# A change to a kernel

A Trainium2 kernel in Tile. Each change is traced through the code before it is run; then its result is given, and at the end why.

## The inputs

From the reference program:

~~~python
kernel_name = 'mk_xattn_seq_d1_seqx_r2_d3dc25'
_drawn_inputs = setup_inputs
def setup_inputs(seed: int=0):
    np.random.seed(seed)
    _w = jnp.asarray
    def _rec_inputs():
        import jax
        import jax.numpy as jnp
        _rk = jax.random.key(seed)
        x = -0.0003929 + 0.9999 * jax.random.normal(jax.random.fold_in(_rk, 1), (8, 512, 1024), jnp.float32)
        _lenS = 512 - jax.random.randint(jax.random.fold_in(_rk, 7), (8,), 0, max(1, 512 // 4) + 1, jnp.int32)
        _lenS2 = 512 - jax.random.randint(jax.random.fold_in(_rk, 8), (8,), 0, max(1, 512 // 4) + 1, jnp.int32)
        _ctx_2048P = jax.random.normal(jax.random.fold_in(_rk, 11), (8, 16, 1024), jnp.float32)
        _ctx_2048c = jax.random.dirichlet(jax.random.fold_in(_rk, 511), 0.3 * jnp.ones((16,), jnp.float32), (8, 512))
        _ctx_2048t = jnp.einsum('bsk,bkd->bsd', _ctx_2048c, _ctx_2048P)
        _ctx_2048t = _ctx_2048t * jax.lax.rsqrt(jnp.mean(jnp.square(_ctx_2048t)) + 1e-12) * 0.953939
        ctx_2048 = 2.81802e-05 + 1.00001 * (_ctx_2048t + 0.3 * jax.random.normal(jax.random.fold_in(_rk, 611), (8, 512, 1024), jnp.float32))
        return (x, ctx_2048)
    x, ctx_2048 = _rec_inputs()
    def _L0_xattn_setup():
        import jax, jax.numpy as jnp
        import numpy as np
        B, C1, C2, N = (8, 512, 512, 1024)
        D = C2 // 8
        key = jax.random.key(seed)
        ks = jax.random.split(key, 8)
        s1 = 1.0 / np.sqrt(C1)
        s2 = 1.0 / np.sqrt(C2)
        return {'x1': jax.random.normal(ks[0], (B, C1, N), jnp.float32), 'x2': jax.random.normal(ks[1], (B, C2, N), jnp.float32), 'Wq': jax.random.uniform(ks[2], (D, C1), jnp.float32, -s1, s1), 'bq': jax.random.uniform(ks[3], (D,), jnp.float32, -s1, s1), 'Wk': jax.random.uniform(ks[4], (D, C2), jnp.float32, -s2, s2), 'bk': jax.random.uniform(ks[5], (D,), jnp.float32, -s2, s2), 'Wv': jax.random.uniform(ks[6], (C1, C2), jnp.float32, -s2, s2), 'bv': jax.random.uniform(ks[7], (C1,), jnp.float32, -s2, s2)}
    _L0_xattn_all = _L0_xattn_setup()
    _L0_xattn_in = {k: v for k, v in _L0_xattn_all.items() if k in ('Wq', 'bq', 'Wk', 'bk', 'Wv', 'bv')}
    del _L0_xattn_all
    return {'x': x, 'ctx_2048': ctx_2048, 'L0_xattn_Wq': _L0_xattn_in['Wq'], 'L0_xattn_bq': _L0_xattn_in['bq'], 'L0_xattn_Wk': _L0_xattn_in['Wk'], 'L0_xattn_bk': _L0_xattn_in['bk'], 'L0_xattn_Wv': _L0_xattn_in['Wv'], 'L0_xattn_bv': _L0_xattn_in['bv']}
def setup_inputs(seed=0):
    import zlib
    import numpy as np
    out = dict(_drawn_inputs(seed))
    spreads = {}
    factors = {'L0_xattn_bq': 2.746, 'L0_xattn_bk': 8.0}
    for name, (base, spread) in spreads.items():
        noise = np.random.default_rng([zlib.crc32(name.encode()), seed]).standard_normal(out[name].shape)
        drawn = base * np.exp(spread * noise) if base else spread * noise
        out[name] = jnp.asarray(drawn.astype(out[name].dtype))
    for name, factor in factors.items():
        out[name] = (out[name] * factor).astype(out[name].dtype)
    return out
~~~

## The kernel

This version passes the check below.

~~~python
from contextlib import ExitStack
import concourse.bass as bass
import concourse.tile as tile
from concourse import mybir
from concourse.bass import ts
from concourse.bass_isa import ReduceOp
from concourse._compat import with_exitstack
F32 = mybir.dt.float32
AF = mybir.ActivationFunctionType
ALU = mybir.AluOpType
@with_exitstack
def kernel_body(
    ctx: ExitStack,
    tc: tile.TileContext,
    x1: bass.AP,
    x2: bass.AP,
    x2T: bass.AP,
    wqk: bass.AP,
    bqk: bass.AP,
    wvT: bass.AP,
    bv: bass.AP,
    out: bass.AP,
):
    nc = tc.nc
    P = 128
    B, C, N = x1.shape
    D = wqk.shape[3]
    CT = C // P
    H = 512
    MH = N // P // 2
    WARM = 12
    lo, hi = slice(0, D), slice(D, 2 * D)
    const = ctx.enter_context(tc.tile_pool(name="const", bufs=1))
    sb = ctx.enter_context(tc.tile_pool(name="sb", bufs=1))
    dram = ctx.enter_context(
        tc.tile_pool(name="dram", bufs=2, space=bass.MemoryType.DRAM)
    )
    ps_s = ctx.enter_context(
        tc.tile_pool(name="ps_s", bufs=2, space=bass.MemoryType.PSUM)
    )
    ps_a = ctx.enter_context(
        tc.tile_pool(name="ps_a", bufs=1, space=bass.MemoryType.PSUM)
    )
    wqk_sb = const.tile([P, 2, CT, D], F32, name="wqk_sb")
    bqk_sb = const.tile([P, 2], F32, name="bqk_sb")
    wq_sb, wk_sb = wqk_sb[:, 0], wqk_sb[:, 1]
    bq_sb, bk_sb = bqk_sb[:, 0:1], bqk_sb[:, 1:2]
    bv_sb = const.tile([P, CT], F32, name="bv_sb")
    w = {
        k: const.tile([P, 2, C // 2], F32, name=f"w_{k}")
        for k in ("11", "12", "21", "22", "S1", "S2", "S4")
    }
    def load_values():
        for r in range(2):
            for k in range(2):
                nc.sync.dma_start(w[f"{r + 1}{k + 1}"], wvT[r, k])
    def left_sums(a, *ks):
        for k in ks:
            x, y, op = {
                "S1": ("21", "22", ALU.add),
                "S2": ("11", "S1", ALU.subtract),
                "S3": ("11", "21", ALU.subtract),
                "S4": ("12", "S2", ALU.add),
            }[k]
            nc.vector.tensor_tensor(a["21" if k == "S3" else k], a[x], a[y], op)
            if k == "S3":
                a["S3"] = a["21"]
    class Batch:
        def __init__(self, b):
            self.b = b
            self.a, self.e, self.t, self.y, self.o = {}, {}, {}, {}, {}
            self.mx, self.top, self.den, self.few, self.rden = {}, {}, {}, {}, {}
            self.tmp, self.bank = {}, {}
            self.inner = {}
    def load_x(s, x):
        s.x = sb.tile([P, CT, N], F32, tag="x", name=f"x_{s.b}_{x.tensor.name}")
        for c in range(CT):
            nc.sync.dma_start(s.x[:, c, :], x[s.b, ts(c, P), :])
    def load_a(s, *ks):
        for k in ks:
            s.a[k] = sb.tile(
                [P, MH, C // 2], F32, tag=f"a{k}", name=f"a{k}_{s.b}", bufs=1 + (k[0] == "2")
            )
            nc.sync.dma_start(s.a[k], x2T[s.b, int(k[0]) - 1, int(k[1]) - 1])
    def sum_a(s, *ks):
        for k in ks:
            if k != "S3":
                s.a[k] = sb.tile([P, MH, C // 2], F32, tag=f"a{k}", name=f"a{k}_{s.b}")
        left_sums(s.a, *ks)
    def project(s, nm, w_sb, bank=None):
        if bank:
            ps = ps_a.tile([P, H], F32, tag=bank, name=f"ps_{nm}_{s.b}")
        else:
            ps = ps_s.tile([P, 2, H], F32, tag="sc", name=f"ps_{nm}_{s.b}")[:, 0, :]
        for c in range(CT):
            for h, r in ((0, lo), (1, hi)):
                nc.tensor.matmul(
                    ps[r, :],
                    w_sb[:, c, :],
                    s.x[:, c, ts(h, H)],
                    start=(c == 0),
                    stop=(c == CT - 1),
                )
        return ps
    def queries(s):
        ps = project(s, "q", wq_sb)
        s.q = sb.tile([P, N], F32, tag="q", name=f"q_{s.b}", bufs=2)
        for h, r, o in ((0, lo, hi), (1, hi, lo)):
            nc.scalar.activation(
                s.q[r, ts(h, H)], ps[r, :], AF.Identity, bias=bq_sb[r, :]
            )
        for h, r, o in ((0, lo, hi), (1, hi, lo)):
            nc.scalar.dma_start(s.q[o, ts(h, H)], s.q[r, ts(h, H)])
    def keys(s, bank=None):
        ps = project(s, "k", wk_sb, bank)
        s.k = sb.tile([P, H], F32, tag="k", name=f"k_{s.b}", bufs=2)
        nc.scalar.activation(s.k, ps, AF.Identity, bias=bk_sb)
    def scores(s, h, i, bank=None):
        if i == 0:
            s.e[h] = sb.tile([P, 2, MH, H], F32, tag=f"e{h}", name=f"e_{s.b}_{h}")
        e = s.e[h]
        if bank:
            whole = None
            ps = [
                ps_a.tile([P, H], F32, tag=f"{bank}{g}", name=f"ps_s{bank}{g}_{s.b}_{h}_{i}")
                for g in range(2)
            ]
        else:
            whole = ps_s.tile([P, 2, H], F32, tag="sc", name=f"ps_s_{s.b}_{h}_{i}")
            ps = [whole[:, g, :] for g in range(2)]
        for g, r in ((0, lo), (1, hi)):
            nc.tensor.matmul(
                ps[g], s.k[r, ts(i, P)], s.q[r, ts(h, H)], start=True, stop=True
            )
        def copy():
            if bank:
                for g in range(2):
                    nc.scalar.copy(e[:, g, i, :], ps[g])
            else:
                nc.scalar.copy(e[:, :, i, :], whole)
        copy.ps = ps
        return copy
    def fold(s, h, i, kind, op):
        e = s.e[h]
        if i == 1:
            s.mx[h] = sb.tile([P, 2, H], F32, tag="fold", name=f"{kind}_{s.b}_{h}", bufs=2)
        f = s.mx[h]
        nc.vector.tensor_tensor(f, e[:, :, 0, :] if i == 1 else f, e[:, :, i, :], op)
    def fold_halves(s, h, op):
        f = s.mx[h]
        nc.vector.tensor_tensor(f[:, 0, :], f[:, 0, :], f[:, 1, :], op)
    def highest(s, h, halves=True):
        if halves:
            fold_halves(s, h, ALU.max)
        s.top[h] = sb.tile([P, H], F32, tag="top", name=f"top_{s.b}_{h}", bufs=2)
        nc.gpsimd.partition_all_reduce(s.top[h], s.mx[h][:, 0, :], P, ReduceOp.max)
    def total(s, h):
        fold_halves(s, h, ALU.add)
        s.den[h] = sb.tile([P, H], F32, tag="den", name=f"den_{s.b}_{h}", bufs=2)
        nc.gpsimd.partition_all_reduce(s.den[h], s.mx[h][:, 0, :], P, ReduceOp.add)
        s.few[h] = sb.tile([P, H // P], F32, tag="few", name=f"few_{s.b}_{h}", bufs=2)
        nc.gpsimd.dma_start(
            s.few[h], s.den[h][0:1, :].rearrange("o (p f) -> o p f", p=P)
        )
    def shares(s, h):
        nc.vector.reciprocal(s.few[h], s.few[h])
        row = dram.tile([1, H], F32, tag="row", name=f"row_{s.b}_{h}")
        nc.gpsimd.dma_start(row.rearrange("o (p f) -> (o p) f", p=P), s.few[h])
        s.rden[h] = s.den[h]
        nc.gpsimd.dma_start(s.rden[h], row.broadcast_to([P, H]))
    def first_exponentials(s, g, i):
        e = s.e[0][:, g, i, :]
        nc.vector.tensor_tensor(e, e, s.top[0], ALU.subtract)
        nc.scalar.activation(e, e, AF.Exp)
    def lower(s, h, i):
        e = s.e[h][:, :, i, :]
        top = s.top[h].unsqueeze(1).to_broadcast([P, 2, H])
        nc.vector.tensor_tensor(e, e, top, ALU.subtract)
    def exponential(s, h, i):
        e = s.e[h][:, :, i, :]
        nc.scalar.activation(e, e, AF.Exp)
    def exponentials(s, h, i):
        lower(s, h, i)
        exponential(s, h, i)
    def right_sums(t, k):
        x, y = {"T1": ("12", "11"), "T2": ("T1", "22"), "T3": ("22", "12"), "T4": ("21", "T2")}[k]
        nc.vector.tensor_tensor(t[k], t[x], t[y], ALU.add if k == "T4" else ALU.subtract)
    def open_t(s):
        for n in ("T1", "T2"):
            s.t[n] = sb.tile([P, MH, H], F32, tag=f"e{n}", name=f"e{n}_{s.b}")
        e0, e1 = s.e[0], s.e[1]
        s.t |= {"11": e0[:, 0], "12": e1[:, 0], "21": e0[:, 1], "22": e1[:, 1]}
        s.t["T3"] = s.t["12"]
    def sum_t4(s):
        s.t["T4"] = t4 = sb.tile([P, MH, H], F32, tag="eT4", name=f"eT4_{s.b}")
        if s.b < 2:
            sum_e(s, "T4")
            return
        for i in (0, 2):
            nc.scalar.copy(t4[:, i : i + 2, :], s.t["21"][:, i : i + 2, :])
        for i in (0, 2):
            nc.gpsimd.dma_start(t4[:, i : i + 2, :], s.t["T2"][:, i : i + 2, :], accum_op=ALU.add)
    def sum_e(s, *ks):
        for i in (0, 2):
            part = {n: v[:, i : i + 2, :] for n, v in s.t.items()}
            for k in ks:
                right_sums(part, k)
    def sum_y(s, k):
        if k == "T1":
            for n in ("T1", "T2", "T4"):
                s.y[n] = sb.tile([P, 2, H], F32, tag=f"y{n}", name=f"y{n}_{s.b}")
            s.y["T3"] = s.y["12"]
        right_sums(s.y, k)
    HALVES = left, right = slice(0, H // 2), slice(H // 2, H)
    MULT = {
        1: ("11", "11", "a", True),
        2: ("12", "21", "c", True),
        6: ("S2", "T2", "a", False),
        7: ("S3", "T3", "c", True),
        5: ("S1", "T1", "a", False),
        3: ("S4", "22", "a", False),
        4: ("22", "T4", "c", False),
    }
    def multiply(s, stage, i, left, right, n_k, last=False, hook=None):
        ka, kb, bank, opens = MULT[i]
        for j in range(2):
            if opens:
                s.bank[bank, j] = ps_a.tile(
                    [P, H], F32, tag=f"{bank}{j}", name=f"ps_{stage}{bank}{j}_{s.b}_{i}"
                )
            ps = s.bank[bank, j]
            for n in HALVES if last and j else (slice(0, H),):
                for k in range(n_k):
                    nc.tensor.matmul(
                        ps[:, n],
                        left[ka][:, k, ts(j, P)],
                        right[kb][:, k, n],
                        start=opens and k == 0,
                        stop=i in (2, 3, 4) and k == n_k - 1,
                        skip_group_check=True,
                    )
            if i in (1, 6, 5):
                if j == 0:
                    s.tmp[i] = sb.tile([P, 2, H], F32, tag=f"u{i}", name=f"u{stage}{i}_{s.b}")
                nc.scalar.copy(s.tmp[i][:, j, :], ps)
                if hook and j == 0:
                    hook()
    LEFT = (
        ("S1", "21", "22", ALU.add),
        ("S2", "11", "S1", ALU.subtract),
        ("S3", "11", "21", ALU.subtract),
        ("S4", "12", "S2", ALU.add),
    )
    RIGHT = (
        ("T1", "12", "11", ALU.subtract),
        ("T2", "T1", "22", ALU.subtract),
        ("T3", "22", "12", ALU.subtract),
        ("T4", "21", "T2", ALU.add),
    )
    def inner_left(s, i, x, tag):
        v = {f"{p + 1}{q + 1}": x[:, ts(q, MH // 2), ts(p, P)] for p in range(2) for q in range(2)}
        sums = sb.tile([P, 4, MH // 2, P], F32, tag=tag, name=f"aI{i}_{s.b}")
        for z, (k, x, y, op) in enumerate(LEFT):
            v[k] = sums[:, z]
            nc.vector.tensor_tensor(v[k], v[x], v[y], op)
        s.inner[i] = v
    def inner_right(s, i, x, *tags):
        v = {
            f"{q + 1}{r + 1}": x[:, ts(q, MH // 2), ts(r, H // 2)] for q in range(2) for r in range(2)
        }
        shape = [P, 4 // len(tags), MH // 2, H // 2]
        sums = [sb.tile(shape, F32, tag=t, name=f"eI{i}{t}_{s.b}") for t in tags]
        for z, (k, x, y, op) in enumerate(RIGHT):
            v[k] = sums[z // shape[1]][:, z % shape[1]]
            nc.vector.tensor_tensor(v[k], v[x], v[y], op)
        s.inner[i, "t"] = v
    def inner_product(s, i, z, ps, opens, *copies):
        ka, kb, _, _ = MULT[z]
        for k in range(MH // 2):
            nc.tensor.matmul(
                ps,
                s.inner[i][ka][:, k, :],
                s.inner[i, "t"][kb][:, k, :],
                start=opens and k == 0,
                stop=z in (2, 3, 4) and k == MH // 2 - 1,
                skip_group_check=True,
            )
        for copy in copies:
            nc.scalar.copy(copy, ps)
    def inner_bank(s, i, z):
        return ps_s.tile([P, 2, H], F32, tag="sc", name=f"ps_i{i}{z}_{s.b}")[:, 0, left]
    def multiply_2(s):
        chain = ps_a.tile([P, H // 2], F32, tag="c0", name=f"ps_i20_{s.b}")
        second = ps_a.tile([P, H // 2], F32, tag="c1", name=f"ps_i21_{s.b}")
        third = inner_bank(s, 2, 2)
        uv = sb.tile([P, 4, H // 2], F32, tag="i2", name=f"i2_{s.b}")
        u, v = uv[:, 0:2], uv[:, 2:4]
        for z, ps, opens, *copies in (
            (1, chain, True, v[:, 0, :]),
            (2, second, True),
            (6, chain, False, u[:, 0, :]),
            (7, third, True, v[:, 1, :]),
            (5, chain, False, u[:, 1, :]),
            (4, third, False),
            (3, chain, False),
        ):
            inner_product(s, 2, z, ps, opens, *copies)
        def evict():
            u0, u1 = s.tmp[1][:, 0, :], s.tmp[1][:, 1, :]
            s.y["11"] = y = sb.tile([P, 2, H], F32, tag="y11", name=f"y11_{s.b}")
            for out, x, z in (
                (u0[:, left], u0[:, left], v[:, 0, :]),
                (y[:, 0, left], second, u0[:, left]),
                (u1, u1, u.rearrange("p a n -> p (a n)")),
                (y[:, 1, right], v[:, 1, :], u1[:, right]),
                (y[:, 1, left], third, u1[:, left]),
                (y[:, 0, right], chain, u0[:, right]),
            ):
                nc.vector.tensor_tensor(out, x, z, ALU.add)
        return evict
    def multiply_onto(s, i, d_tag, v_tag, hooks={}):
        bank, opens = MULT[i][2:]
        if opens:
            for j in range(2):
                s.bank[bank, j] = ps_a.tile([P, H], F32, tag=f"{bank}{j}", name=f"ps_y{bank}{j}_{s.b}_{i}")
        b0, b1 = (s.bank[bank, j] for j in range(2))
        chain, third = inner_bank(s, i, 0), inner_bank(s, i, 2)
        d = sb.tile([P, 2, 2, H // 2], F32, tag=d_tag, name=f"d{i}_{s.b}", bufs=1 + (d_tag == "a21"))
        v = sb.tile([P, 2, H], F32, tag=v_tag, name=f"v{i}_{s.b}")[:, 0, left]
        steps = {
            1: (chain, True, d[:, 0, 0, :]),
            7: (third, True, v),
            6: (chain, False, d[:, 1, 0, :]),
            2: (b0[:, left], opens),
            5: (chain, False, d[:, 0, 1, :], d[:, 1, 1, :]),
            4: (b1[:, left], opens),
            3: (b0[:, right], False),
        }
        for z in (1, 2, 7, 6, 4, 5, 3) if opens else (1, 7, 6, 2, 5, 4, 3):
            inner_product(s, i, z, *steps[z])
            if z in hooks:
                hooks[z]()
        def complete():
            both = v.unsqueeze(1).to_broadcast([P, 2, H // 2])
            nc.vector.tensor_tensor(d[:, 1], d[:, 1], both, ALU.add)
        return d.rearrange("p j a n -> p j (a n)"), complete
    def multiply_4(s):
        d, complete = multiply_onto(s, 4, "u5" if s.b < B - 1 else "a21", "r")
        complete()
        for j in range(2):
            u6 = s.tmp[6][:, j, :]
            nc.vector.tensor_tensor(u6, u6, d[:, j, :], ALU.add)
    def multiply_7(s, hooks):
        d, complete = multiply_onto(s, 7, "i2", "y12", hooks)
        def add():
            complete()
            for k in (5, 6):
                nc.vector.tensor_tensor(s.tmp[k], s.tmp[k], d, ALU.add)
        return add
    def multiply_3(s, hooks):
        d, complete = multiply_onto(s, 3, "u1", "r", hooks)
        def evict():
            complete()
            s.y["12"] = y = sb.tile([P, 2, H], F32, tag="y12", name=f"y12_{s.b}")
            for j in (1, 0):
                nc.vector.tensor_tensor(y[:, j, :], s.bank["a", j], d[:, j, :], ALU.add)
        return evict
    RESULT = {"11": ("c", 1), "22": ("c", 5), "12": ("a", None), "21": ("c", 6)}
    def evict_y(s, k, steps=(1, 2)):
        bank, add = RESULT[k]
        rden = s.rden.get(int(k[1]) - 1)
        if 1 in steps:
            s.y[k] = sb.tile([P, 2, H], F32, tag=f"y{k}", name=f"y{k}_{s.b}")
        y = s.y[k]
        alone = 7 in s.inner and add in (5, 6)
        for step in steps:
            for j in range(2):
                if step == 1:
                    ps, n = s.bank[bank, j], left if alone and j else slice(0, H)
                    nc.vector.tensor_tensor(y[:, j, n], ps[:, n], s.tmp[add][:, j, n], ALU.add)
                elif alone and j:
                    for x, n in ((y, left), (s.tmp[add], right)):
                        nc.vector.tensor_tensor(y[:, j, n], x[:, j, n], rden[:, n], ALU.mult)
                else:
                    nc.vector.tensor_tensor(y[:, j, :], y[:, j, :], rden, ALU.mult)
    def evict_o(s, k):
        bank, add = RESULT[k]
        r, h = int(k[0]) - 1, int(k[1]) - 1
        def at(x):
            return x[s.b, 2 * r * P : 2 * (r + 1) * P, ts(h, H)].rearrange("(t p) n -> p t n", p=P)
        def bias(j):
            return bv_sb[:, 2 * r + j : 2 * r + j + 1]
        if s.b == B - 1 and add is None:
            for j, n, engine in (
                (0, slice(0, H), nc.sync), (1, left, nc.scalar), (1, right, nc.sync)
            ):
                o = s.x[:, 2 * r + j, ts(h, H)][:, n]
                nc.vector.scalar_tensor_tensor(
                    o, s.bank[bank, j][:, n], bias(j), o, ALU.add, ALU.add
                )
                engine.dma_start(out[s.b, ts(2 * r + j, P), ts(h, H)][:, n], o)
            return
        if s.b == B - 1:
            o = s.x[:, 2 * r : 2 * r + 2, ts(h, H)]
            for j in range(2):
                nc.vector.scalar_tensor_tensor(
                    o[:, j, :], s.bank[bank, j], bias(j), o[:, j, :], ALU.add, ALU.add
                )
            for j in range(2):
                nc.vector.tensor_tensor(o[:, j, :], o[:, j, :], s.tmp[add][:, j, :], ALU.add)
                nc.sync.dma_start(out[s.b, ts(2 * r + j, P), ts(h, H)], o[:, j, :])
            return
        if add is None:
            o = sb.tile([P, 2, H], F32, tag="r", name=f"r_{s.b}")
            for j in range(2):
                nc.scalar.activation(o[:, j, :], s.bank[bank, j], AF.Identity, bias=bias(j))
        else:
            o = s.tmp[add]
            for j in range(2):
                nc.vector.scalar_tensor_tensor(
                    o[:, j, :], s.bank[bank, j], bias(j), o[:, j, :], ALU.add, ALU.add
                )
        nc.gpsimd.dma_start(o, at(x1), accum_op=ALU.add)
        nc.sync.dma_start(at(out), o)
    def add_tile(s, h, i):
        nc.gpsimd.dma_start(s.mx[h], s.e[h][:, :, i, :], accum_op=ALU.add)
    def copy_first(s, h):
        s.mx[h] = sb.tile([P, 2, H], F32, tag="fold", name=f"sum_{s.b}_{h}", bufs=2)
        nc.scalar.copy(s.mx[h], s.e[h][:, :, 0, :])
    def start_sum(s, h):
        copy_first(s, h)
        for i in range(1, MH if s.b > 1 else 2):
            add_tile(s, h, i)
    def sums(s, h):
        for i in range(1, MH):
            fold(s, h, i, "sum", ALU.add)
        total(s, h)
    def head_queries(s, x_sb, h, bank=None):
        if bank:
            ps = ps_a.tile([P, H], F32, tag=bank, name=f"ps_q_{s.b}_{h}")
        else:
            ps = ps_s.tile([P, 2, H], F32, tag="sc", name=f"ps_q_{s.b}_{h}")[:, 0, :]
        def add(*tiles):
            for c in tiles:
                for r in (lo, hi):
                    nc.tensor.matmul(
                        ps[r, :], wq_sb[:, c, :], x_sb[:, c, ts(h, H)], start=(c == 0), stop=(c == CT - 1)
                    )
            if c == CT - 1:
                nc.scalar.activation(s.q[:, ts(h, H)], ps, AF.Identity, bias=bq_sb)
        return add
    def head_keys(s, n, bank):
        ps = ps_a.tile([P, H], F32, tag=bank, name=f"ps_k{bank}_{s.b}")
        def add(*tiles):
            for c in tiles:
                for h, r in ((0, lo), (1, hi)):
                    nc.tensor.matmul(
                        ps[r, n], wk_sb[:, c, :], s.x[:, c, ts(h, H)][:, n], start=(c == 0), stop=(c == CT - 1)
                    )
            if c == CT - 1:
                nc.scalar.activation(s.k[:, n], ps[:, n], AF.Identity, bias=bk_sb)
        return add
    def head(s):
        s.q = sb.tile([P, N], F32, tag="q", name=f"q_{s.b}", bufs=2)
        s.k = sb.tile([P, H], F32, tag="k", name=f"k_{s.b}", bufs=2)
        x1_sb = sb.tile([P, CT, N], F32, tag="x", name="x1_head")
        x2_sb = sb.tile([P, 2, MH, H], F32, tag="e1", name="x2_head")
        s.x = x2_sb.rearrange("p a (b t) n -> p (a b) (t n)", t=2)
        def load_x1(c, h):
            nc.sync.dma_start(
                x1_sb[:, c : c + 2, ts(h, H)],
                x1[s.b, c * P : (c + 2) * P, ts(h, H)].rearrange("(t p) n -> p t n", p=P),
            )
        nc.gpsimd.dma_start(bqk_sb, bqk)
        nc.gpsimd.dma_start(bv_sb, bv)
        nc.scalar.dma_start(wqk_sb, wqk)
        warm = const.tile([P, P], F32, name="warm")
        nc.vector.memset(warm, 0.0)
        ps = ps_a.tile([P, H], F32, tag="a0", name="ps_warm")
        for _ in range(WARM):
            nc.tensor.matmul(ps[:, 0:P], warm, warm, start=True, stop=True)
        load_x1(0, 0)
        load_x1(2, 0)
        for n in HALVES:
            for c in range(CT):
                to, of = (
                    x.rearrange("p (h n) -> p h n", h=2)[:, :, n]
                    for x in (s.x[:, c, :], x2[s.b, ts(c, P), :])
                )
                nc.sync.dma_start(to, of)
        nc.scalar.activation(warm[:, 0:1], warm[:, 0:1], AF.Exp)
        load_x1(0, 1)
        load_x1(2, 1)
        load_a(s, "21", "22", "11", "12")
        load_values()
        tiles = range(CT)
        head_queries(s, x1_sb, 0, "c1")(*tiles)
        head_keys(s, left, "c0")(*tiles)
        more_keys = head_keys(s, right, "a0")
        more_keys(0)
        s.mx[0] = f = sb.tile([P, 2, H], F32, tag="fold", name=f"max_{s.b}_0", bufs=2)
        copies = [scores(s, 0, i) for i in range(2)]
        for g in range(2):
            nc.scalar.copy(s.e[0][:, g, 0, :], copies[0].ps[g])
            nc.vector.tensor_tensor(f[:, g, :], s.e[0][:, g, 0, :], copies[1].ps[g], ALU.max)
        fold_halves(s, 0, ALU.max)
        more_keys(*tiles[1:])
        copies[1]()
        more_queries = head_queries(s, x1_sb, 1)
        more_queries(0)
        for i, bank in ((2, "a"), (3, "c")):
            copy = scores(s, 0, i, bank)
            for g in range(2):
                nc.vector.tensor_tensor(f[:, 0, :], f[:, 0, :], copy.ps[g], ALU.max)
            copy()
        highest(s, 0, halves=False)
        sum_a(s, "S1", "S2")
        more_queries(*tiles[1:])
        load_x(states[1], x1)
        copies = [scores(s, 1, 0), scores(s, 1, 1), scores(s, 1, 2, "c")]
        for g in range(2):
            for i in range(MH):
                first_exponentials(s, g, i)
        for copy in copies:
            copy()
        fold(s, 0, 1, "sum", ALU.add)
        fold(s, 0, 2, "sum", ALU.add)
        fold(s, 1, 1, "max", ALU.max)
        fold(s, 0, 3, "sum", ALU.add)
    def head_second(s, n):
        scores(s, 1, 3)()
        for i in range(2, MH):
            fold(s, 1, i, "max", ALU.max)
        queries(n)
        load_x(n, x2)
        highest(s, 1)
        sum_a(s, "S3", "S4")
        for i in range(MH):
            exponentials(s, 1, i)
    def scores_and(n, h, bank, project):
        for i in range(MH):
            scores(n, h, i, bank if i == 2 else None)()
        project()
    def nothing():
        pass
    def period(s, n, nn, nnn):
        seven = 2 <= s.b < B - 2 or n is None
        def first(i, hook=None):
            multiply(s, "y", i, s.a, s.t, MH, hook=hook)
        def second(i):
            multiply(s, "o", i, w, s.y, 2, n is None and i == 3)
        open_t(s)
        if n is None:
            load_x(s, x1)
        first(1)
        if s.b == 0:
            head_second(s, n)
        sum_e(s, "T1", "T2")
        if s.b < 2:
            total(s, 0)
        else:
            shares(s, 0)
        if n:
            load_a(n, "11")
        if s.b == 0:
            first(2)
            evict_y(s, "11", (1,))
            keys(n)
            load_x(nn, x1)
            sum_t4(s)
            sums(s, 1)
            shares(s, 0)
        else:
            evict = multiply_2(s)
            sums(s, 1)
            evict()
            if s.b == 1:
                shares(s, 0)
            sum_t4(s)
            sum_a(s, "S4")
        sum_e(s, "T3")
        if n:
            load_a(n, "21", "22")
        first(6)
        if s.b == 1:
            inner_right(s, 4, s.t["T4"], "eT2")
        if s.b:
            inner_left(s, 3, s.a["S4"], "aI3")
        if s.b > 1 and not seven:
            inner_left(s, 4, s.a["22"], "a12")
        if seven:
            inner_left(s, 7, s.a["S3"], "yT4")
            inner_right(s, 7, s.t["T3"], "yT1", "yT2")
        def add_exponential(i):
            exponential(n, 0, i)
            add_tile(n, 0, i)
        def next_queries():
            queries(nn)
            load_x(nn, x2)
        def next_keys():
            keys(nn)
            if nnn:
                load_x(nnn, x1)
        if n:
            scores_and(n, 0, "c", next_queries if nn else nothing)
            for i in range(1, MH):
                fold(n, 0, i, "max", ALU.max)
            highest(n, 0)
        if s.b == 0:
            inner_left(s, 4, s.a["22"], "a12")
            inner_right(s, 4, s.t["T4"], "eT2")
            inner_left(s, 3, s.a["S4"], "aI3")
        shares(s, 1)
        if seven:
            hooks = [{}, {}]
            if n:
                for i in range(MH):
                    lower(n, 0, i)
                hooks = [
                    {
                        1: lambda: copy_first(n, 0),
                        6: lambda: add_exponential(1),
                        5: lambda: add_exponential(2),
                    },
                    {6: lambda: add_exponential(3)},
                ]
            first(5, (lambda: exponential(n, 0, 0)) if n else None)
            inner_right(s, 3, s.t["22"], "eT1")
            inner_left(s, 4, s.a["22"], "a12")
            add_7 = multiply_7(s, hooks[0])
            add_7()
            evict_3 = multiply_3(s, hooks[1])
            evict_y(s, "22", (1,))
            if n:
                evict_3()
            inner_right(s, 4, s.t["T4"], "eT2")
            if not n:
                evict_3()
        else:
            first(5)
            if s.b == 0:
                inner_right(s, 3, s.t["22"], "eT1")
                for i in range(MH):
                    lower(n, 0, i)
            else:
                for i in range(MH):
                    exponentials(n, 0, i)
                start_sum(n, 0)
                inner_right(s, 3, s.t["22"], "eT1")
            first(7)
            if s.b > 1:
                inner_right(s, 4, s.t["T4"], "eT2")
            evict_3 = multiply_3(s, {})
            if s.b:
                evict_y(s, "22", (1,))
                evict_3()
            else:
                evict_3()
                evict_y(s, "22", (1,))
        for k in ("11", "12", "22"):
            evict_y(s, k, (2,))
        if s.b == 1:
            inner_left(s, 4, s.a["22"], "a12")
        if n:
            scores_and(n, 1, "a", nothing)
            if s.b == 0:
                exponential(n, 0, 0)
            if nn:
                next_keys()
        sum_y(s, "T1")
        sum_y(s, "T2")
        if n:
            if s.b == 0:
                left_sums(w, "S1", "S2")
            for i in range(1, MH):
                fold(n, 1, i, "max", ALU.max)
            highest(n, 1)
        multiply_4(s)
        if s.b == 0:
            for i in range(1, MH):
                exponential(n, 0, i)
            start_sum(n, 0)
        if n:
            load_a(n, "12")
        evict_y(s, "21")
        if s.b and n:
            total(n, 0)
        second(1)
        if s.b == 0:
            left_sums(w, "S3", "S4")
        sum_y(s, "T3")
        sum_y(s, "T4")
        second(6)
        if nn:
            exponentials(n, 1, 0)
            exponentials(n, 1, 1)
        second(2)
        evict_o(s, "11")
        if n and not nn:
            exponentials(n, 1, 0)
            exponentials(n, 1, 1)
        if s.b == 0:
            add_tile(n, 0, 2)
        second(5)
        if n:
            exponentials(n, 1, 2)
            exponentials(n, 1, 3)
        second(7)
        if s.b and n:
            sum_a(n, "S1", "S2")
        evict_o(s, "22")
        if n:
            if s.b == 0:
                add_tile(n, 0, 3)
                sum_a(n, "S1", "S2")
            sum_a(n, "S3")
            inner_left(n, 2, n.a["12"], "aS4")
            inner_right(n, 2, n.e[0][:, 1], "eT4")
            second(3)
            evict_o(s, "12")
            second(4)
            evict_o(s, "21")
        else:
            second(4)
            evict_o(s, "21")
            second(3)
            evict_o(s, "12")
    states = [Batch(b) for b in range(B)] + [None, None, None]
    with tc.manual_schedule():
        head(states[0])
        for b in range(B):
            period(*states[b : b + 4])
_OUT = (8, 512, 1024)
def kernel(x, ctx_2048, L0_xattn_Wq, L0_xattn_bq, L0_xattn_Wk, L0_xattn_bk, L0_xattn_Wv, L0_xattn_bv):
    import numpy as _np
    import concourse.bacc as _bacc
    import concourse.tile as _tile
    from concourse.bass_utils import run_bass_kernel_spmd as _run
    laid = {
        "x1": _np.asarray(x),
        "x2": _np.asarray(ctx_2048),
        "x2T": _np.asarray(ctx_2048).reshape(8, 2, 256, 2, 4, 128).transpose(0, 1, 3, 5, 4, 2),
        "wqk": _np.stack([_np.asarray(L0_xattn_Wq), _np.asarray(L0_xattn_Wk)]).reshape(2, 64, 4, 128).transpose(3, 0, 2, 1),
        "bqk": _np.stack([_np.asarray(L0_xattn_bq), _np.asarray(L0_xattn_bk)] * 2).reshape(2, 2, 64).transpose(0, 2, 1).reshape(128, 2),
        "wvT": _np.asarray(L0_xattn_Wv).reshape(2, 256, 2, 2, 128).transpose(0, 2, 4, 3, 1),
        "bv": _np.asarray(L0_xattn_bv).reshape(-1, 128).T,
    }
    nc = _bacc.Bacc("TRN2", target_bir_lowering=False, num_devices=1)
    arrays, args = {}, []
    for name, a in laid.items():
        a = _np.ascontiguousarray(a)
        arrays[f"in_{name}_dram"] = a
        args.append(nc.dram_tensor(f"in_{name}_dram", a.shape, mybir.dt.from_np(a.dtype), kind="ExternalInput").ap())
    args.append(nc.dram_tensor("out_0_dram", _OUT, F32, kind="ExternalOutput").ap())
    with _tile.TileContext(nc) as tc:
        kernel_body(tc, *args)
    r = _run(nc, [arrays], core_ids=[0])
    return r.results[0]["out_0_dram"]
~~~

## The check

Each version is built for the chip and then run in the instruction-level simulator with its race detector on. The run must end, and the outputs must be finite and agree with the reference within bounds. A version can fail by a data race, a semaphore race, a deadlock, NaN or inf, wrong values, a read of memory that it has not written, or a refusal by the build. The simulator fills memory that was never written with NaN and refuses most reads of bytes that still belong to an earlier tile. Tile gives a tile its slot at its first write; tiles of one tag take their slots in the order in which the code first writes them, while other ready work may be reordered; a deadlock over slots is found when the kernel is built. The race detector takes semaphore waits and drains, with what follows from them, as order. Queue order serves between TensorE's matmuls and transposes, except in the row-tile case below; on another engine it does not order a compute instruction's write after an earlier compute instruction's read, whatever the distance. It also counts as data races, when nothing orders them, two engines on one PSUM bank and 32-partition quadrant, reads included; two matmuls from different row tiles of one tiling mode into one bank and quadrant; and two Pool instructions in which different Q7 cores both read or both write the same 16 partitions, the cores being counted from each operand's start partition. A wait on an engine's compute instruction covers its earlier compute instructions. Most reads of SBUF or PSUM bytes last written under another tensor's name are refused, padding included.

## Change 1, to the kernel above

~~~diff
--- before.py
+++ after.py
@@ -28,7 +28,7 @@
     CT = C // P
     H = 512
     MH = N // P // 2
-    WARM = 12
+    WARM = 10
     lo, hi = slice(0, D), slice(D, 2 * D)
     const = ctx.enter_context(tc.tile_pool(name="const", bufs=1))
     sb = ctx.enter_context(tc.tile_pool(name="sb", bufs=1))
@@ -258,17 +258,19 @@
         ("T4", "21", "T2", ALU.add),
     )
     def inner_left(s, i, x, tag):
-        v = {f"{p + 1}{q + 1}": x[:, ts(q, MH // 2), ts(p, P)] for p in range(2) for q in range(2)}
+        m = x.shape[1] // 2
+        v = {f"{p + 1}{q + 1}": x[:, ts(q, m), ts(p, P)] for p in range(2) for q in range(2)}
         sums = sb.tile([P, 4, MH // 2, P], F32, tag=tag, name=f"aI{i}_{s.b}")
         for z, (k, x, y, op) in enumerate(LEFT):
-            v[k] = sums[:, z]
+            v[k] = sums[:, z, 0:m]
             nc.vector.tensor_tensor(v[k], v[x], v[y], op)
         s.inner[i] = v
     def inner_right(s, i, x, *tags):
+        m = x.shape[1] // 2
         v = {
-            f"{q + 1}{r + 1}": x[:, ts(q, MH // 2), ts(r, H // 2)] for q in range(2) for r in range(2)
+            f"{q + 1}{r + 1}": x[:, ts(q, m), ts(r, H // 2)] for q in range(2) for r in range(2)
         }
-        shape = [P, 4 // len(tags), MH // 2, H // 2]
+        shape = [P, 4 // len(tags), m, H // 2]
         sums = [sb.tile(shape, F32, tag=t, name=f"eI{i}{t}_{s.b}") for t in tags]
         for z, (k, x, y, op) in enumerate(RIGHT):
             v[k] = sums[z // shape[1]][:, z % shape[1]]
@@ -276,13 +278,14 @@
         s.inner[i, "t"] = v
     def inner_product(s, i, z, ps, opens, *copies):
         ka, kb, _, _ = MULT[z]
-        for k in range(MH // 2):
+        x, y = s.inner[i][ka], s.inner[i, "t"][kb]
+        for k in range(x.shape[1]):
             nc.tensor.matmul(
                 ps,
-                s.inner[i][ka][:, k, :],
-                s.inner[i, "t"][kb][:, k, :],
+                x[:, k, :],
+                y[:, k, :],
                 start=opens and k == 0,
-                stop=z in (2, 3, 4) and k == MH // 2 - 1,
+                stop=z in (2, 3, 4) and k == x.shape[1] - 1,
                 skip_group_check=True,
             )
         for copy in copies:
@@ -319,7 +322,7 @@
                 nc.vector.tensor_tensor(out, x, z, ALU.add)
         return evict
     def multiply_onto(s, i, d_tag, v_tag, hooks={}):
-        bank, opens = MULT[i][2:]
+        bank, opens = MULT[i % 10][2:]
         if opens:
             for j in range(2):
                 s.bank[bank, j] = ps_a.tile([P, H], F32, tag=f"{bank}{j}", name=f"ps_y{bank}{j}_{s.b}_{i}")
@@ -336,7 +339,12 @@
             4: (b1[:, left], opens),
             3: (b0[:, right], False),
         }
-        for z in (1, 2, 7, 6, 4, 5, 3) if opens else (1, 7, 6, 2, 5, 4, 3):
+        order = {
+            7: (1, 2, 7, 6, 4, 5, 3),
+            17: (1, 2, 7, 6, 4, 3, 5),
+            14: (1, 7, 2, 6, 4, 3, 5),
+        }
+        for z in order.get(i, (1, 7, 6, 2, 5, 4, 3)):
             inner_product(s, i, z, *steps[z])
             if z in hooks:
                 hooks[z]()
@@ -357,6 +365,15 @@
             for k in (5, 6):
                 nc.vector.tensor_tensor(s.tmp[k], s.tmp[k], d, ALU.add)
         return add
+    def multiply_17(s):
+        d, complete = multiply_onto(s, 17, "aS4", "i2")
+        complete()
+        for k in (5, 6):
+            nc.vector.tensor_tensor(s.tmp[k], s.tmp[k], d, ALU.add)
+    def multiply_14(s):
+        d, complete = multiply_onto(s, 14, "aI3", "a12")
+        complete()
+        nc.vector.tensor_tensor(s.tmp[6], s.tmp[6], d, ALU.add)
     def multiply_3(s, hooks):
         d, complete = multiply_onto(s, 3, "u1", "r", hooks)
         def evict():
@@ -401,13 +418,19 @@
                 engine.dma_start(out[s.b, ts(2 * r + j, P), ts(h, H)][:, n], o)
             return
         if s.b == B - 1:
-            o = s.x[:, 2 * r : 2 * r + 2, ts(h, H)]
-            for j in range(2):
+            o, u = s.x[:, 2 * r : 2 * r + 2, ts(h, H)], s.tmp[add]
+            whole = slice(0, H)
+            parts = [(0, whole), (1, left if k == "22" else whole)]
+            for j, n in parts:
                 nc.vector.scalar_tensor_tensor(
-                    o[:, j, :], s.bank[bank, j], bias(j), o[:, j, :], ALU.add, ALU.add
+                    o[:, j, n], s.bank[bank, j][:, n], bias(j), o[:, j, n], ALU.add, ALU.add
                 )
-            for j in range(2):
-                nc.vector.tensor_tensor(o[:, j, :], o[:, j, :], s.tmp[add][:, j, :], ALU.add)
+            if k == "22":
+                nc.vector.scalar_tensor_tensor(
+                    o[:, 1, right], u[:, 1, right], bias(1), o[:, 1, right], ALU.add, ALU.add
+                )
+            for j, n in parts:
+                nc.vector.tensor_tensor(o[:, j, n], o[:, j, n], u[:, j, n], ALU.add)
                 nc.sync.dma_start(out[s.b, ts(2 * r + j, P), ts(h, H)], o[:, j, :])
             return
         if add is None:
@@ -627,6 +650,9 @@
             first(5, (lambda: exponential(n, 0, 0)) if n else None)
             inner_right(s, 3, s.t["22"], "eT1")
             inner_left(s, 4, s.a["22"], "a12")
+            if not n:
+                inner_left(s, 17, w["S3"], "aS1")
+                inner_left(s, 14, w["22"], "aS2")
             add_7 = multiply_7(s, hooks[0])
             add_7()
             evict_3 = multiply_3(s, hooks[1])
@@ -689,7 +715,11 @@
         if s.b == 0:
             left_sums(w, "S3", "S4")
         sum_y(s, "T3")
+        if not n:
+            inner_right(s, 17, s.y["T3"], "a11")
         sum_y(s, "T4")
+        if not n:
+            inner_right(s, 14, s.y["T4"], "eT1")
         second(6)
         if nn:
             exponentials(n, 1, 0)
@@ -705,7 +735,10 @@
         if n:
             exponentials(n, 1, 2)
             exponentials(n, 1, 3)
-        second(7)
+        if n:
+            second(7)
+        else:
+            multiply_17(s)
         if s.b and n:
             sum_a(n, "S1", "S2")
         evict_o(s, "22")
@@ -721,7 +754,7 @@
             second(4)
             evict_o(s, "21")
         else:
-            second(4)
+            multiply_14(s)
             evict_o(s, "21")
             second(3)
             evict_o(s, "12")
~~~

### Trace

**Step 1, the hunks in order.**
- `WARM` goes from 12 to 10: fewer warm-up matmuls into tag a0.
- `inner_left` and `inner_right` take `m = x.shape[1] // 2` instead of `MH // 2`. The left sums are `sums[:, z, 0:m]`.
- `inner_product` loops over `x.shape[1]` of the left operand.
- `multiply_onto` looks up `MULT[i % 10]` and takes its order from a table with entries 7, 17 and 14.
- `multiply_17` is new: d in aS4, v in i2, banks c0 and c1 opened. It adds d to u5 and u6.
- `multiply_14` is new: d in aI3, v in a12, banks c0 and c1 continued. It adds d to u6.
- The last batch's `evict_o` takes half widths for "22" only.
- `period`, only when `not n`: left sums in aS1 and aS2, right sums in a11 and eT1. `second(7)` and `second(4)` give way to the new functions.

**Step 2, WARM.** The loop writes `ps[:, 0:P]` with start and stop each time, and nothing reads the tile. Two matmuls fewer change only time.

**Step 3, the `m` change for the old callers.** MH = 1024 / 128 / 2 = 4. For s.a and s.t operands `x.shape[1]` is 4, so m = 2, as before. `sums[:, z, 0:2]` is the full extent, and `inner_product` loops k = 0, 1 with stop at k = 1. `m` is computed before the loop rebinds `x`, so the rebinding does no harm.

**Step 4, `m` for the new callers.** `w["S3"]` is [128, 2, 256], so m = 1. Its blocks are `x[:, 0:1, 0:128]` and the three others, all [128, 1, 128]. `sums` is [128, 4, 2, 128], of which only index 0 of the third dimension is written. Does anything read index 1? `v[k]` has shape[1] = 1, so the k loop makes one trip and reads k = 0 only. `inner_right` has shape [128, 4, 1, 256], all of it written by z = 0..3. The matmul is K = 128, M = 128, N = 256, and it fits half a bank.

**Step 5, the sources.** Are `w["S3"]` and `w["22"]` valid in batch 7? Batch 0 ran `left_sums(w, "S3", "S4")`, which sets `a["S3"] = a["21"]`, holding 11 - 21. `w["22"]` keeps its loaded block. `s.y["T3"]` aliases `s.y["12"]` and is read after `sum_y(s, "T3")`; T4 is read after `sum_y(s, "T4")`. Each source has a writer under its own name.

**Step 6, the slots.** Could a reused slot block in a cycle?
- aS1 was last read by `first(5)`, and aS2 by `first(6)`. Both come before the new `inner_left` calls, and no later code uses a["S1"] or a["S2"].
- a11 was read by `first(1)`. eT1 held eI3, read in `multiply_3`.
- aS4 held S4, read by `inner_left(s, 3, ...)` and, through its blocks, in `multiply_3`. aI3 was read in `multiply_3`, and a12 held aI4, read in `multiply_4`.
- i2 held d7, read by `add_7`.

Sizes: aS1, aS2, a11, aS4, aI3, a12 and i2 are 4 KiB tags with 4 KiB tiles. eT1 is 8 KiB and gets 4 KiB. No tag grows. In tag "sc", `multiply_17` takes two slots and `multiply_14` takes the next two after the scalar copies of 17; those copies wait only on earlier matmuls. No cycle appears.

**Step 7, the algebra and the order.** In 17 the order is 1, 2, 7, 6, 4, 3, 5. The chain gets P1, copied to d[0,0]. P6 is added and copied to d[1,0]; P5 is added last and copied to d[0,1] and d[1,1]. P3 goes to b0 right, not into the chain, so moving it ahead of 5 changes nothing. `complete` adds v (P7) to both halves of d[1]. The four quarters are P2 + P1, P3 + U4, P4 + U3, and U3 + P5. The last one is wholly in d[1], right half, so bank b1 right receives no product.

**Step 8, the accumulate flags.** `MULT[17 % 10]` is ("c", opens). Product 2 starts on b0 left, which clears that bank's bits, as the Trainium skill's PSUM page states. Product 3, without start, then overwrites b0 right. Product 4 starts on b1 left. In 14 `opens` is False, so 2 and 4 accumulate on the left halves and 3 on b0 right. That is sound for every region written.

**Step 9, who writes c1 right?** `multiply_17` allocates a new `s.bank["c", 1]` tile, [128, 512]. Its only writer there is `4: (b1[:, left], opens)`, columns 0..255. `multiply_14` uses the same tile and the same line, again the left half only. Nothing in `period` writes columns 256..511 under this tile's name. The slot earlier held the tile that `second(2)` opened, which filled all 512 columns under another name.

**Step 10, the "22" eviction.** `parts` is [(0, whole), (1, left)]. For j = 1 the bank is read on `left` alone. The right half comes from `u[:, 1, right]` plus bias plus the residual, and u5 already holds d. The DMA of `o[:, 1, :]` follows both halves. This eviction avoids the gap.

**Step 11, the "21" eviction.** With k = "21", `left if k == "22" else whole` gives `whole`. For j = 1 the instruction is `scalar_tensor_tensor(o[:, 1, 0:512], s.bank["c", 1][:, 0:512], ...)`. Does `multiply_14` fill the right half first? By step 9 it does not: its right-hand quarter went into u6 through d. Columns 256..511 are therefore read while they still hold the tile of `second(2)`. `evict_y` guards the same situation with `alone = 7 in s.inner and add in (5, 6)`, which covers 6 as well as 5; the new code covers 5 only.

**Step 12, the remaining place.** `second(3)` follows on bank a with `last` set, and its eviction takes the `add is None` branch, which is untouched. The tensors of "12" are whole.

**Step 13, weighing.** The slots, shapes and flags close. The fault of step 11 is certain on every schedule in batch 7: VectorE reads half a PSUM bank that the current tile never wrote and that was last written under an earlier tile's name. The forecast is a refused read in the "21" eviction. If that read were let through, wrong values in output rows 384..511, columns 256..511 of batch 7 would follow.

Verdict before the run: it reads memory that it has not written, or goes out of bounds (chance of passing: 4 in 100).

### Result

The version read memory that it had not written, or went out of bounds.

~~~text
RuntimeError: Attempt to read data for psum tensor ps_yc1_7_17_3434 (id: 245) accessed memory that's potentially conflicting with
  - ps_oc1_7_2_3417 (line 228, id: 243)
~~~

## Trying a fix

Step 11 found it: `ps_yc1_7_17_3434` (id 245) is the c1 tile opened by `multiply_17`, and `ps_oc1_7_2_3417` (id 243, line 228) is the tile of `second(2)` whose bytes remain in columns 256..511. The "21" eviction needs the half-width form of "22"; "11" must stay whole.

~~~diff
--- before.py
+++ after.py
@@ -421,10 +421,10 @@
             o, u = s.x[:, 2 * r : 2 * r + 2, ts(h, H)], s.tmp[add]
             whole = slice(0, H)
-            parts = [(0, whole), (1, left if k == "22" else whole)]
+            parts = [(0, whole), (1, whole if k == "11" else left)]
             for j, n in parts:
                 nc.vector.scalar_tensor_tensor(
                     o[:, j, n], s.bank[bank, j][:, n], bias(j), o[:, j, n], ALU.add, ALU.add
                 )
-            if k == "22":
+            if k != "11":
                 nc.vector.scalar_tensor_tensor(
                     o[:, 1, right], u[:, 1, right], bias(1), o[:, 1, right], ALU.add, ALU.add
~~~

Both evictions after `multiply_17` now read c1 on its left half only. For "21" the right half of row tile 1 takes u6, which holds M1 + M6 and both d tiles, plus bias and residual once. "11" still reads the full tile of `second(2)`. No tile or slot is added. The remaining risk is a fault hidden behind the refused read: wrong values from the new inner products or a race in reused slots. Both look unlikely from the algebra and reader order. Chance of passing: 92 in 100.

The patched version passed the check.

The run confirms that the read is no longer refused and that the outputs agree; the patched version was not run on a chip. The patch cures the fault: "21" takes the right half of row tile 1 from u6, bias and residual, where the value lies. It adds no order and gives up nothing of the change. The printed code shows no other place to mend; `evict_y` already guards its case through `alone`.

## Why change 1 failed

The deciding rule is the check's: most reads of bytes last written under another tensor's name are refused, and this VectorE read is one of them. A half-width bank tile therefore has to be read at half width by each eviction that uses it, and the fourth quarter has to come from `s.tmp[add]`. Before change 1 the full-width `second(7)` filled c1 first.

A chip would be harmed (not run): the stale product of `second(2)` would be added into batch 7, rows 384 to 511, columns 256 to 511.

The trace in hindsight. The forecast was right, and steps 9 and 11 decided it. Recounting gives m = 1 for `w["S3"]`, 256 unwritten columns, and rows 384 to 511 for r = 1, j = 1. One clause of step 6 is too narrow: the scalar copies of 17 wait not only on earlier matmuls but also for the slots of aS4 and i2, whose earlier VectorE readers the same step lists; no cycle follows from it. The patched version keeps the slots, aliases and product orders of steps 5 to 8 unchanged, and its run passed with them.

To carry over. When a full-width product is replaced by one that leaves part of a PSUM tile unwritten, check every later eviction of that bank, including those after products that continue the same tile, and confirm each reads only the written columns.
